# A change to a kernel

A Trainium2 kernel in raw Bass. Each change is traced through the code before it is run; then its result is given, and at the end why.

## The inputs

The reference program's inputs, by name, type and shape:

~~~text
r_num_feat1: float32 [512]
r_num_feat2: float32 [512]
r_score: float32 [512]
r_user_id: int32 [512]
r_cand_item_id: int32 [512]
r_cand_item_cat: int32 [512]
r_exp_item_id: int32 [512, 200]
r_exp_item_cat: int32 [512, 200]
r_ipv_item_id: int32 [512, 200]
r_ipv_item_cat: int32 [512, 200]
L0_rec_emb_item_id: float32 [12500, 64]
L0_rec_emb_item_cat: float32 [1000, 32]
L0_rec_emb_user: float32 [12500, 32]
L0_rec_att_w1: float32 [384, 96]
L0_rec_att_b1: float32 [96]
L0_rec_att_w2: float32 [96, 1]
L0_rec_att_b2: float32 [1]
L0_rec_fc1_w: float32 [322, 200]
L0_rec_fc1_b: float32 [200]
L0_rec_bn1_g: float32 [200]
L0_rec_bn1_b: float32 [200]
L0_rec_bn1_m: float32 [200]
L0_rec_bn1_v: float32 [200]
L0_rec_fc2_w: float32 [200, 80]
L0_rec_fc2_b: float32 [80]
L0_rec_bn2_g: float32 [80]
L0_rec_bn2_b: float32 [80]
L0_rec_bn2_m: float32 [80]
L0_rec_bn2_v: float32 [80]
L0_rec_fc3_w: float32 [80, 1]
L0_rec_fc3_b: float32 [1]
~~~

## The kernel

This version passes the check below. Parts that the changes do not touch are left out, as marked.

~~~python
from contextlib import ExitStack
import concourse.bass as bass
from concourse import mybir
ALU = mybir.AluOpType
ACT = mybir.ActivationFunctionType
F32 = mybir.dt.float32
I32 = mybir.dt.int32
F16 = mybir.dt.float16
BF16 = mybir.dt.bfloat16
U32 = mybir.dt.uint32
AX_X = mybir.AxisListType.X
P = 128
GB = 16
R = P // GB
SEQS = 2
UNITS = 4
Q = 32
HOT_TILES = (5, 4, 4, 4)
HOT_CHUNKS = len(HOT_TILES)
HOT = sum(HOT_TILES)
HALVES = 2
PER_HALF = HOT_CHUNKS // HALVES
CHUNK_AT = [sum(HOT_TILES[:c]) for c in range(HOT_CHUNKS + 1)]
HALF_AT = CHUNK_AT[::PER_HALF]
BN_EPS = 1e-05
def recommend(nc, num1, num2, score, user_id, cand_id, cand_cat, exp_id, exp_cat, ipv_id, ipv_cat,
# ... lines 27 to 29 left out
    B, L = exp_id.shape
    N_ITEM, D_ID = emb_item.shape
    N_CAT, D_CAT = emb_cat.shape
    N_USER, D_USER = emb_user.shape
    D = D_ID + D_CAT
    H1, H2 = fc2_w.shape
    HC = H1 // 2
    NG = B // GB
    NP = B // P
    T = L // R
    TT = 4
    TB = -(-T // TT)
    PIECES = D // Q
    PIECE = [(*divmod(i, P // Q), *divmod(i, PIECES)) for i in range(P // Q * PIECES)]
    ROUNDS = GB * PIECES * Q // P
# ... lines 45 to 47 left out
    assert N_CAT <= 1 << SHIFT and N_ITEM << SHIFT < 1 << 24 and T * R == L
    N_WEIGHTS = 23
    COLD = T - HOT
    CK = -(-N_CAT // P)
    TURNS = NG * SEQS // UNITS
    BLOCK_TURNS = TURNS // NP
    BANKS = UNITS * TB
    PRES = UNITS * NH
    PRE_RING = 3
    TURN_RING = 2 + PRE_RING
    BUILDS = UNITS * HALVES
    HOTS = UNITS * HOT_CHUNKS
    NQ = P // Q
    QB = GB // NQ
    assert QB == NQ and PIECES * Q == D
    CUTS = [0, 4, 6, 7, 8, 9, 11, 14, 18, T]
    with ExitStack() as ctx:
        def sb(name, shape, dt=F32):
            return ctx.enter_context(nc.sbuf_tensor(name, shape, dt))
        def ps(name, shape, dt=F32):
            return ctx.enter_context(nc.psum_tensor(name, shape, dt))
        def sem(name):
# ... lines 70 to 77 stand in the diff
        key = sb("key", [P, SEQS, L])
        MAX_ROUNDS = T + BLOCK_TURNS - 1
        sort_mem = sb("sort_mem", [P, SEQS * R * MAX_ROUNDS])
        ranked = sort_mem[:].rearrange("p (s r t) -> p s r t", s=SEQS, r=R)
        key2 = sort_mem[:, 0:SEQS * L].rearrange("p (s l) -> p s l", s=SEQS)
# ... lines 83 to 92 stand in the diff
        one_idx = sb("one_idx", [P, 3, NP], I32)
        cand_rows = sb("cand_rows", [P, NP, D])
        user_rows = sb("user_rows", [P, NP, D_USER])
        last_index = sb("last_index", [P, 1], I32)
        last_row = sb("last_row", [P, D_ID])
        last_rows = sb("last_rows", [P, T, D_ID])
        w1 = sb("w1", [D, 4, D])
        w_seq = sb("w_seq", [D, D])
        w_tgt = sb("w_tgt", [D, D])
        b2 = sb("b2", [P, 1])
        cand_t = sb("cand_t", [D, B])
        bias_q = sb("bias_q", [P, B // QB, PIECES])
        b1_w2 = sb("b1_w2", [D, 2])
        b1_w2_q = sb("b1_w2_q", [P, PIECES, 2])
        misc_t = sb("misc_t", [XM, B])
        pooled_t = [sb(f"pooled_t{s}", [D, B]) for s in range(SEQS)]
        sel = sb("sel", [P, GB])
        fold_sel = sb("fold_sel", [P, GB])
        w2_q = sb("w2_q", [P, PIECES, Q])
        cat_f = sb("cat_f", [P, CK, D_CAT])
        cat_rest = sb("cat_rest", [P, CK, D_CAT])
# ... lines 114 to 122 stand in the diff
        bias_g = [sb(f"bias_g{i}", [P, ROUNDS]) for i in range(2)]
        mix = [sb(f"mix{i}", [D, GB, D]) for i in range(2)]
        hot_ids = [sb(f"hot_ids{s}", [P, HOT * P], F16) for s in range(SEQS)]
        TILE_WORDS = CK * P // 2
        arena = sb("arena", [P, HOT * TILE_WORDS])
        one_hot = [arena[:, at * TILE_WORDS:end * TILE_WORDS].bitcast(BF16)
                   .rearrange("p (c x) -> p c x", c=CK) for at, end in zip(HALF_AT, HALF_AT[1:])]
        seq_t = [sb(f"seq_t{s}", [D, GB, L]) for s in range(SEQS)]
        hidden = [sb(f"hidden{s}", [P, ROUNDS, L]) for s in range(SEQS)]
        logits = [sb(f"logits{s}", [P, L]) for s in range(SEQS)]
        neg_max = [sb(f"neg_max{s}", [P, 1]) for s in range(SEQS)]
        exps = [sb(f"exps{s}", [P, L]) for s in range(SEQS)]
        total = [sb(f"total{s}", [P, 1]) for s in range(SEQS)]
        inv = [sb(f"inv{s}", [P, 1]) for s in range(SEQS)]
        probs = [sb(f"probs{s}", [P, T]) for s in range(SEQS)]
        spread = [sb(f"spread{s}", [P, T, GB]) for s in range(SEQS)]
        pooled_rows = sb("pooled_rows", [P, D])
        fc1_m = sb("fc1_m", [XM, H1])
        fc1_x = sb("fc1_x", [D, 3, H1])
# ... lines 142 to 144 left out
        bn2 = sb("bn2", [H2, 5, 1])
        bn1_w = sb("bn1_w", [HC, 4, 2])
        bn2_w = sb("bn2_w", [H2, 4, 1])
        fc3_bias = sb("fc3_bias", [1, 1])
        h1 = arena[0:HC, 0:2 * B].rearrange("h (c b) -> h c b", c=2)
        h2 = arena[0:H2, 2 * B:3 * B]
        fin = [sb("score_row", [1, B])[:], *(arena[0:1, k * B:(k + 1) * B] for k in range(3, 5)),
               sb("log_row", [1, B])[:], sb("mlp_row", [1, B])[:]]
        PARTS = [slice(0, B - GB), slice(B - GB, B)]
        turned = [ps(f"turned{i}", [P, TT * P]) for i in range(2)]
# ... lines 155 to 161 stand in the diff
        ids_loaded = sem("ids_loaded")
        ids_used = sem("ids_used")
        ones_loaded = sem("ones_loaded")
        weights_loaded = sem("weights_loaded")
        ident_set = sem("ident_set")
        step = sem("step")
        top_found = sem("top_found")
        top_cut = sem("top_cut")
# ... lines 170 to 177 stand in the diff
        one_ready = sem("one_ready")
        last_ready = sem("last_ready")
        last_filled = sem("last_filled")
        last_row_in = sem("last_row_in")
        one_gathered = sem("one_gathered")
        head_turned = sem("head_turned")
        head_copied = sem("head_copied")
# ... lines 185 to 192 stand in the diff
        hot_loaded = [sem(f"hot_loaded{u}") for u in range(UNITS)]
        slot_free = sem("slot_free")
        index_seen = sem("index_seen")
        tiles_known = sem("tiles_known")
        rows_seen = sem("rows_seen")
        mix_scaled = sem("mix_scaled")
        mix_ready = sem("mix_ready")
        group_set = sem("group_set")
        one_hot_ready = sem("one_hot_ready")
        hot_ready = sem("hot_ready")
        hot_summed = sem("hot_summed")
        turned_ready = sem("turned_ready")
        turned_read = sem("turned_read")
# ... lines 206 to 208 left out
        score_read = sem("score_read")
# ... lines 210 to 217 left out
        pooled_read = sem("pooled_read")
# ... lines 219 to 226 left out
        stored = sem("stored")
        block = ctx.enter_context(nc.Block())
        def nth(turn, n, each):
            return turn * each + (each + n + 1)
        def landed(turn, v):
            return turn * 16 + (v // UNITS + 1) * 16
        def landed_probs(turn, v):
            return (turn + v // UNITS + 1) * (16 * NQ)
        def group_of(turn, v):
            return turn * (UNITS // SEQS) + v // SEQS
# ... lines 237 to 243 stand in the diff
                    body(0, n, True, False)
                    start = 1
                if n < NP - 1:
                    with eng.Fori(start, stop) as turn:
                        body(turn, n, False, False)
                    next_block(n + 1)
                else:
                    with eng.Fori(start, stop - 1) as turn:
                        body(turn, n, False, False)
                    body(TURNS - 1, n, False, True)
        def load_columns(eng, dst, v, p):
            return eng.dma_start(dst, v.rearrange("(c p) -> p c", p=p), allow_slow_non_contiguous=True)
        @block.sync
        def _(sp):
            def load_ids(n):
                for s, (item, cat) in enumerate(((exp_id, exp_cat), (ipv_id, ipv_cat))):
                    sp.dma_start(raw_item[:, s], item[n * P:(n + 1) * P, :]).then_inc(ids_loaded, 16)
                    sp.dma_start(raw_cat[:, s], cat[n * P:(n + 1) * P, :]).then_inc(ids_loaded, 16)
# ... lines 262 to 266 left out
            load_columns(sp, b1_w2[:, 0:1], att_b1, D).then_inc(w, 16)
            sp.dma_start(b1_w2[:, 1:2], att_w2).then_inc(w, 16)
            sp.dma_start(b2[:], bass.AP(att_b2.tensor, 0, [[0, P], [1, 1]])).then_inc(w, 16)
# ... lines 270 to 273 left out
            sp.dma_start(fc1_x[:], fc1_w[XM:XM + 3 * D, :].rearrange("(k p) n -> p k n", k=3)).then_inc(w, 16)
# ... lines 275 to 277 left out
            sp.dma_start(fin[0], score.rearrange("(a n) -> a n", a=1)).then_inc(w, 16)
            for k, v in enumerate((fc1_b, bn1_g, bn1_b, bn1_m, bn1_v)):
                load_columns(sp, bn1[:, k], v, HC).then_inc(w, 16)
            for k, v in enumerate((fc2_b, bn2_g, bn2_b, bn2_m, bn2_v)):
                load_columns(sp, bn2[:, k], v, H2).then_inc(w, 16)
            full = N_CAT // P
            sp.dma_start(cat_f[:, 0:full], emb_cat[0:full * P, :].rearrange("(c p) d -> p c d", p=P)).then_inc(cat_loaded, 16)
            sp.wait_ge(cat_split, 1)
            sp.dma_start(cat_f[0:N_CAT - full * P, full], emb_cat[full * P:N_CAT, :]).then_inc(cat_loaded, 16)
            def load_index(turn, v):
                g, s = group_of(turn, v), v % SEQS
# ... lines 289 to 297 stand in the diff
                for q in range(NQ):
                    sp.dma_start(probs[v % SEQS][q * Q:(q + 1) * Q, :],
                                 exps[v % SEQS][q * Q:q * Q + QB, :].rearrange("b (r t) -> b r t", r=R))\
                        .then_inc(probs_moved[v % UNITS], 16)
            sp.wait_ge(ids_used, 1)
            load_ids(1)
# ... lines 304 to 310 stand in the diff
            load_ids(2)
            def body(turn, n_block, first, last):
                for u in range(UNITS):
                    if not (first and u == 0):
# ... lines 315 to 324 stand in the diff
                        sp.wait_ge(one_hot_ready, nth(turn, (u + 1) * HALVES - 1, BUILDS))
                        sp.sem_inc(slot_free, 1)
                        load_hot(turn, u + SEQS)
            def next_block(n):
                if n + 2 < NP:
                    sp.wait_ge(ids_used, n + 2)
                    load_ids(n + 2)
            turns(sp, body, next_block)
            move_probs(TURNS - 1, UNITS - 1)
            sp.wait_ge(out_ready, len(PARTS))
# ... lines 335 to 337 left out
        def _(pool):
            nc.gpsimd.memset(ident[:], 0.0).then_inc(ident_set, 1)
            nc.gpsimd.memset(sel[:], 1.0).then_inc(ident_set, 1)
            pool.wait_ge(ident_set, 2)
            nc.gpsimd.affine_select(out=ident[:], in_=ident[:], compare_op=ALU.not_equal, fill=1.0, base=0,
                                    pattern=[[-1, P]], channel_multiplier=1).then_inc(ident_set, 1)
            nc.gpsimd.affine_select(out=sel[:], in_=sel[:], compare_op=ALU.is_ge, fill=0.0, base=0,
                                    pattern=[[-R, GB]], channel_multiplier=1).then_inc(ident_set, 1)
            nc.gpsimd.iota(cat_no_i[:], pattern=[[P, CK]], base=0, channel_multiplier=1).then_inc(cat_numbered, 1)
            pool.wait_ge(ident_set, 4)
            nc.gpsimd.affine_select(out=sel[:], in_=sel[:], compare_op=ALU.is_ge, fill=0.0, base=R - 1,
                                    pattern=[[R, GB]], channel_multiplier=-1).then_inc(ident_set, 1)
            nc.gpsimd.memset(fold_sel[:], 0.0).then_inc(ident_set, 1)
            for q in range(NQ):
                pool.wait_ge(ident_set, 6 + q)
                nc.gpsimd.affine_select(out=fold_sel[:], in_=fold_sel[:], compare_op=ALU.not_equal, fill=1.0,
                                        base=-q * Q, pattern=[[-1, GB]], channel_multiplier=1).then_inc(ident_set, 1)
            def gather(dst, table, index, done):
                pool.indirect_dma_start(dst, None, table,
                                        bass.IndirectOffsetOnAxis(ap=index.bitcast(U32), axis=0)).then_inc(done, 16)
# ... lines 358 to 360 left out
            for n in range(NP):
                gather(cand_rows[:, n, 0:D_ID], emb_item, one_idx[:, 0, n:n + 1], one_gathered)
                gather(cand_rows[:, n, D_ID:D], emb_cat, one_idx[:, 1, n:n + 1], one_gathered)
                gather(user_rows[:, n], emb_user, one_idx[:, 2, n:n + 1], one_gathered)
            pool.wait_ge(last_filled, 1)
            def gather_cat(u, t, tiles_done=1):
                pool.indirect_dma_start(rows[u][:, t, D_ID:D], None, emb_cat,
                                        bass.IndirectOffsetOnAxis(ap=cats[u][:, t:t + 1].bitcast(U32), axis=0))\
                    .then_inc(gathered[u], 16 * tiles_done)
            def gather_tiles(u, c, count):
                lo = CUTS[c]
                if lo == T:
# ... lines 373 to 375 left out
                    for t in range(lo, CUTS[c + 1]):
                        gather(rows[u][:, t, 0:D_ID], emb_item, items[u][:, t:t + 1], gathered[u])
                    gather_tiles(u, c + 1, count)
                with pool.Else():
                    filled = min(T - lo, 15)
                    pool.dma_start(rows[u][:, lo:T, 0:D_ID], last_rows[:, lo:T, :]).then_inc(gathered[u], 16 * filled)
                    gather_cat(u, 0, 1 + T - lo - filled)
            pool.sem_inc(tiles_known, UNITS)
            pool.sem_inc(index_seen, UNITS)
            with pool.Fori(0, TURNS) as turn:
# ... lines 386 to 391 stand in the diff
                    gather_tiles(u, 0, count)
                    for t in range(1, COLD):
                        gather_cat(u, t)
        @block.vector
        def _(dve):
            steps = [0]
            def link(ins):
                steps[0] += 1
                ins.then_inc(step, 1)
                dve.wait_ge(step, steps[0])
# ... lines 402 to 404 left out
            last = v.tensor_scalar(last_index[:], key2[:, 0, 0:1], float(N_ITEM - 1), None, ALU.add)
            last.then_inc(last_ready, 1)
# ... lines 407 to 411 left out
            def rounds_before(n):
                return T + sum((stop - start) * rounds for start, stop, rounds in map(share, range(n - 1)))
            def make_keys(n):
# ... lines 415 to 424 left out
                dve.sem_inc(ids_used, 1)
            def sort_round(at, top):
                for s in range(SEQS):
                    if not isinstance(at, int) or at > 0:
                        dve.wait_ge(top_cut, at * SEQS + (s + 1 - SEQS))
                        dve.sem_inc(sort_wait, 1)
                    v.max(top(s), key[:, s, :]).then_inc(top_found, 1)
                for s in range(SEQS):
                    dve.wait_ge(top_found, at * SEQS + (s + 1))
                    dve.sem_inc(sort_wait, 1)
                    v.match_replace(key[:, s, :], top(s), key[:, s, :], -1.0).then_inc(top_cut, 1)
# ... lines 436 to 466 stand in the diff
            link(v.tensor_copy(cat_parts[:, :, 1], cat_rest[:]))
            link(v.tensor_tensor(cat_f[:], cat_rest[:], cat_parts[:, :, 1], ALU.subtract))
            v.tensor_copy(cat_parts[:, :, 2], cat_f[:]).then_inc(cat_split, 1)
            dve.wait_ge(cat_numbered, 1)
            link(v.tensor_copy(cat_no[:], cat_no_i[:]))
            dve.wait_ge(weights_loaded, 16 * N_WEIGHTS)
            v.tensor_tensor(w_seq[:], w1[:, 0], w1[:, 2], ALU.add).then_inc(head_copied, 1)
            v.tensor_tensor(w_tgt[:], w1[:, 1], w1[:, 2], ALU.subtract).then_inc(head_copied, 1)
            dve.wait_ge(head_turned, 1)
            v.tensor_copy(cand_t[:], turned[0][0:D, :]).then_inc(head_copied, 1)
            v.tensor_copy(misc_t[0:D_USER, :], turned[1][0:D_USER, :]).then_inc(head_copied, 1)
            dve.wait_ge(head_turned, 2)
            link(v.tensor_copy(b1_w2_q[:], turned[0][:, 0:PIECES * 2].rearrange("p (r k) -> p r k", k=2)))
            for r in range(PIECES):
                v.tensor_scalar(bias_q[:, :, r], misc_ps[:, r * (B // QB):(r + 1) * (B // QB)], b1_w2_q[:, r, 0:1], None,
# ... lines 482 to 486 left out
            v.memset(pool_ps, 0.0).then_inc(pool_cleared, 1)
# ... lines 488 to 500 left out
            for done, each in ((group_set, UNITS), (one_hot_ready, BUILDS), (hot_summed, HOTS),
                               (score_read, UNITS), (max_ready, UNITS), (inv_ready, UNITS), (probs_ready, UNITS),
                               (spread_ready, UNITS), (mix_scaled, UNITS // SEQS), (mix_ready, UNITS // SEQS)):
                dve.sem_inc(done, each)
            def body(turn, n_block, first, last):
                def mix_out(u):
                    i = u // SEQS
                    g = group_of(turn, u)
                    cand, bias, m = cand_g[i % 2], bias_g[i % 2], mix[i % 2]
                    dve.wait_ge(pre_read, nth(turn, (u + SEQS - UNITS) * NH - 1, PRES))
                    v.tensor_copy(cand[:], cand_t[:, bass.ds(g * GB, GB)]).then_inc(group_set, 1)
                    v.tensor_copy(bias[:], bias_q[:].rearrange("p f r -> p (f r)")[:, bass.ds(g * ROUNDS, ROUNDS)]).then_inc(group_set, 1)
                    dve.wait_ge(group_set, nth(turn, 2 * i + 1, UNITS))
                    v.tensor_tensor(m[:], w1[:, 3:4].broadcast_to([D, GB, D]),
                                    cand[:].rearrange("d (b o) -> d b o", o=1).broadcast_to([D, GB, D]),
                                    ALU.mult).then_inc(mix_scaled, 1)
                    dve.wait_ge(mix_scaled, nth(turn, i, UNITS // SEQS))
                    v.tensor_tensor(m[:], m[:],
                                    w_seq[:].rearrange("d (o n) -> d o n", o=1).broadcast_to([D, GB, D]),
                                    ALU.add).then_inc(mix_ready, 1)
                def one_hot_out(u, half, chunks=range(CK)):
                    if chunks[0] == 0:
                        if half == 0:
                            dve.wait_ge(hot_loaded[u % UNITS], landed(turn, u))
                        dve.wait_ge(hot_ready, nth(turn, (u - 1) * HOT_CHUNKS + (half + 1) * PER_HALF - 1, HOTS))
                    for k in chunks:
                        ins = v.tensor_scalar(one_hot[half][:, k, :],
                                              hot_ids[u % SEQS][:, HALF_AT[half] * P:HALF_AT[half + 1] * P],
                                              cat_no[:, k:k + 1], None, ALU.is_equal)
                    if chunks[-1] == CK - 1:
                        ins.then_inc(one_hot_ready, 1)
                def hot_sum(u, c):
                    n = u * HOT_CHUNKS + c
                    t, tiles = COLD + CHUNK_AT[c], HOT_TILES[c]
                    if c == 0:
                        dve.wait_ge(pooled_ready, nth(turn, u - UNITS, UNITS))
                    dve.wait_ge(hot_ready, nth(turn, n, HOTS))
                    v.tensor_reduce(rows[u % UNITS][:, t:t + tiles, D_ID:D],
                                    hot_ps[n % 2][:, 0:tiles * D].rearrange("p (t k d) -> p t d k", k=3, d=D_CAT),
                                    AX_X, ALU.add).then_inc(hot_summed, 1)
                def score_out(u):
                    s = u % SEQS
                    dve.wait_ge(score_ready, nth(turn, u, UNITS))
                    v.tensor_scalar(logits[s][:], score_ps, b2[:, 0:1], None, ALU.add).then_inc(score_read, 1)
                def max_out(u):
                    s = u % SEQS
                    dve.wait_ge(score_read, nth(turn, u, UNITS))
                    v.tensor_reduce(neg_max[s][:], logits[s][:], AX_X, ALU.max, negate=True).then_inc(max_ready, 1)
# ... lines 549 to 554 left out
                def spread_out(u):
# ... lines 556 to 558 left out
                    v.tensor_tensor(spread[s][:],
                                    probs[s][:].rearrange("p (t o) -> p t o", o=1).broadcast_to([P, T, GB]),
                                    sel[:].rearrange("p (o b) -> p o b", o=1).broadcast_to([P, T, GB]),
                                    ALU.mult).then_inc(spread_ready, 1)
                def hot_out(u, after, between, late):
# ... lines 564 to 568 left out
                    part = -(-CK // (HOT_CHUNKS - PER_HALF + 1))
                    for i in range(0, CK, part):
                        if after:
                            one_hot_out(u + 1, 0, range(i, min(i + part, CK)))
                        if i // part < HOT_CHUNKS - PER_HALF:
                            hot_sum(u, PER_HALF + i // part)
                start, stop, rounds = share(n_block)
# ... lines 576 to 578 left out
                def sort_rounds(slot):
                    for i in range(rounds):
                        if slots[i] == slot:
                            sort_round((turn - start) * rounds + (rounds_before(n_block + 1) + i),
# ... lines 583 to 587 left out
                for u in range(UNITS):
                    behind = not (first and u == 0)
                    if behind:
                        score_out(u - 1)
                        max_out(u - 1)
                    def late():
                        if u % SEQS == SEQS - 1:
                            mix_out(u + 1)
                        sort_rounds(2 * u + 1)
                    sort_rounds(2 * u)
                    if behind:
                        probs_out(u - 1)
                    if last and u == UNITS - 1:
                        spread_out(u - 1)
# ... lines 602 to 607 stand in the diff
                        .then_inc(tops_kept, 1)
                if last:
                    score_out(UNITS - 1)
                    max_out(UNITS - 1)
                    probs_out(UNITS - 1)
                    spread_out(UNITS - 1)
            def next_block(n):
                dve.wait_ge(tops_kept, share(n - 1)[1])
                finish_block(n, rounds_before(n + 1))
                if n + 1 < NP:
                    make_keys(n + 1)
            turns(dve, body, next_block)
            for k, cols in enumerate(PARTS):
                dve.wait_ge(fc_read, (6, 8)[k])
                v.tensor_tensor(fin[1][:, cols], fin[3][:, cols], fin[4][:, cols], ALU.subtract).then_inc(logit_ready, 1)
                dve.wait_ge(exp_ready, k + 1)
                link(v.tensor_scalar(fin[3][:, cols], fin[2][:, cols], 1.0, None, ALU.add))
                v.reciprocal(fin[1][:, cols], fin[3][:, cols]).then_inc(out_ready, 1)
        @block.scalar
# ... lines 627 to 643 stand in the diff
            store_block(0)
            for k, (w, n) in enumerate(((bn1_w, 1), (bn2_w, 3))):
                act.wait_ge(bn_ready, n)
                nc.scalar.activation(w[:, 1], w[:, 0], ACT.Sqrt).then_inc(root_ready, 1)
            act.wait_ge(score_step, 2)
            nc.scalar.activation(fin[3], fin[2], ACT.Ln).then_inc(score_step, 1)
            for done, each in ((pre_read, PRES), (exps_ready, UNITS), (turned_read, BANKS), (pooled_copied, UNITS),
                               (pooled_read, UNITS)):
                act.sem_inc(done, each)
            def body(turn, n_block, first, last):
                def turn_out(u, after_three):
                    act.wait_ge(pre_ready, nth(turn, (u - 2 + 1) * NH - 1, PRES))
                    for k in range(TB):
                        n = min(TT, T - k * TT)
                        act.wait_ge(turned_ready, nth(turn, u * TB + k, BANKS))
                        src = turn_ring[k % TURN_RING][:, 0:n * P].rearrange("d (t b r) -> d t b r", t=n, b=GB)
                        dst = seq_t[u % SEQS][:].rearrange("d b (r t) -> d t b r", r=R)[:, k * TT:k * TT + n]
                        nc.scalar.activation(dst, src, ACT.Copy).then_inc(turned_read, 1)
                        if k == TB - 1:
                            after_three()
                def relu_out(u):
# ... lines 665 to 667 left out
                    for k in range(NH):
                        n = u * NH + k
                        act.wait_ge(pre_ready, nth(turn, n, PRES))
                        for j in range(2):
                            r = 2 * k + j
                            ins = nc.scalar.activation(hidden[s][:, r, :], pre[k % PRE_RING][:, j, 0:L], ACT.Relu,
                                                       bias=bias_g[i][:, r:r + 1])
                        ins.then_inc(pre_read, 1)
# ... lines 676 to 680 left out
                def pool_copy(u):
                    act.wait_ge(pooled_ready, nth(turn, u, UNITS))
                    nc.scalar.activation(pooled_rows[:], pool_ps, ACT.Copy).then_inc(pooled_copied, 1)
                def fold_out(u):
                    act.wait_ge(folded, nth(turn, u, UNITS))
                    nc.scalar.activation(pooled_t[u % SEQS][:, bass.ds(group_of(turn, u) * GB, GB)],
                                         fold_ps, ACT.Copy).then_inc(pooled_read, 1)
# ... lines 688 to 694 left out
                if last:
# ... lines 696 to 699 left out
            def relu_1(cols, n):
                act.wait_ge(bn_ready, 4)
                for c in range(2):
                    act.wait_ge(fc_ready, n + c)
                    nc.scalar.activation(h1[:, c, cols], turned[c][0:HC, cols], ACT.Relu, bias=bn1_w[:, 3, c:c + 1],
# ... lines 705 to 709 left out
            def mlp_out(cols, n):
                act.wait_ge(fc_ready, n)
                nc.scalar.activation(fin[4][:, cols], misc_ps[0:1, cols], ACT.Identity, bias=fc3_bias[:, 0:1])\
# ... lines 713 to 716 left out
            turns(act, body, store_block)
            relu_2(PARTS[0], 3)
            relu_1(PARTS[1], 4)
            mlp_out(PARTS[0], 6)
            relu_2(PARTS[1], 7)
            exp_logit(0)
            mlp_out(PARTS[1], 8)
            exp_logit(1)
        @block.tensor
        def _(pe):
            mm = nc.tensor.matmul
            for done, each in ((rows_seen, UNITS), (hot_ready, HOTS), (turned_ready, BANKS), (pre_ready, PRES),
# ... lines 729 to 757 stand in the diff
                   cand_t[:].rearrange("d (f b) -> d b f", b=QB)[:, b], start=True, stop=True)
                ins = mm(turned[0][quad, 2 * r:2 * r + 2], ident[0:D, part], b1_w2[:], start=True, stop=True)
            ins.then_inc(head_turned, 1)
            pe.wait_ge(head_copied, 4 + PIECES)
            pe.wait_ge(pool_cleared, 1)
            pe.wait_ge(cat_split, 2)
            def body(turn, n_block, first, last):
                def hot(u, chunks):
                    for c in chunks:
                        n = u * HOT_CHUNKS + c
                        pe.wait_ge(hot_summed, nth(turn, n - 2, HOTS))
                        half = c // PER_HALF
                        pe.wait_ge(one_hot_ready, nth(turn, u * HALVES + half, BUILDS))
                        for t in range(HOT_TILES[c]):
                            column = (CHUNK_AT[c] - HALF_AT[half] + t) * P
                            for k in range(CK):
                                ins = mm(hot_ps[n % 2][:, t * D:(t + 1) * D], one_hot[half][:, k, column:column + P],
                                         cat_parts[:, k].rearrange("p k d -> p (k d)"), start=(k == 0), stop=(k == CK - 1))
                        ins.then_inc(hot_ready, 1)
                def turn_rows(u):
                    pe.wait_ge(gathered[u], (turn + 1) * (16 * (T + COLD)))
# ... lines 779 to 784 stand in the diff
                            if k * TT + j - COLD in CHUNK_AT:
                                c = CHUNK_AT.index(k * TT + j - COLD)
                                pe.wait_ge(hot_summed, nth(turn, u * HOT_CHUNKS + c, HOTS))
                            ins = nc.tensor.transpose(turn_ring[k % TURN_RING][:, j * P:(j + 1) * P], rows[u][:, k * TT + j, :],
                                                      ident[:])
                        ins.then_inc(turned_ready, 1)
                    pe.sem_inc(rows_seen, 1)
                def hide(u):
                    pe.wait_ge(turned_read, nth(turn, (u + 1) * TB - 1, BANKS))
                    pe.wait_ge(mix_ready, nth(turn, u // SEQS, UNITS // SEQS))
                    for k in range(NH):
                        n = u * NH + k
                        if k >= PRE_RING:
                            pe.wait_ge(pre_read, nth(turn, n - PRE_RING, PRES))
                        for j in range(2):
                            four, round_of_four = divmod(2 * k + j, PIECES)
                            for r, q, b, part in PIECE:
                                if r == round_of_four:
                                    b += four * QB
                                    ins = mm(pre[k % PRE_RING][q * Q:(q + 1) * Q, j, 0:L],
                                             mix[u // SEQS][:, b, part * Q:(part + 1) * Q], seq_t[u % SEQS][:, b, :],
                                             start=True, stop=True)
                        ins.then_inc(pre_ready, 1)
# ... lines 808 to 820 stand in the diff
                        ins = mm(pool_ps[q * Q:q * Q + GB, :], spread[u % SEQS][:, t, :], rows[u % UNITS][:, t, :],
                                 start=(t < NQ), stop=(t + NQ >= T))
                    ins.then_inc(pooled_ready, 1)
                def fold(u):
                    pe.wait_ge(pooled_copied, nth(turn, u, UNITS))
                    mm(fold_ps, pooled_rows[:], fold_sel[:], start=True, stop=True).then_inc(folded, 1)
                if first:
                    hot(0, range(HOT_CHUNKS))
                for u in range(UNITS):
                    behind = not (first and u == 0)
                    ahead = not (last and u == UNITS - 1)
                    turn_rows(u)
                    if ahead:
# ... lines 834 to 862 stand in the diff
                    o = turned[c][0:HC, cols]
                    mm(o, fc1_m[:, half], misc_t[:, cols], start=True, stop=False)
                    mm(o, fc1_x[:, 0, half], cand_t[:, cols], start=False, stop=False)
                    mm(o, fc1_x[:, 1, half], pooled_t[0][:, cols], start=False, stop=False)
                    mm(o, fc1_x[:, 2, half], pooled_t[1][:, cols], start=False, stop=True).then_inc(fc_ready, 1)
            def fc_2(cols):
                for c in range(2):
                    ins = mm(fc2_ps[:, cols], fc2[:, c], h1[:, c, cols], start=(c == 0), stop=(c == 1))
# ... lines 871 to 877 stand in the diff
            fc_1(PARTS[1])
            pe.wait_ge(fc_read, 3)
            fc_3(PARTS[0])
            pe.wait_ge(fc_read, 5)
            fc_2(PARTS[1])
            pe.wait_ge(fc_read, 7)
            fc_3(PARTS[1])
_INS = ['r_num_feat1', 'r_num_feat2', 'r_score', 'r_user_id', 'r_cand_item_id', 'r_cand_item_cat',
        'r_exp_item_id', 'r_exp_item_cat', 'r_ipv_item_id', 'r_ipv_item_cat',
        'L0_rec_emb_item_id', 'L0_rec_emb_item_cat', 'L0_rec_emb_user',
# ... lines 888 to 892 left out
def kernel(**inputs):
# ... lines 894 to 899 left out
    for name in _INS:
        a = _np.ascontiguousarray(inputs[name])
        arrays[f"in_{name}_dram"] = a
        args.append(nc.dram_tensor(f"in_{name}_dram", a.shape, _mybir.dt.from_np(a.dtype), kind="ExternalInput").ap())
    for i, (shape, dtype) in enumerate(_OUTS):
        dt = _mybir.dt.from_np(_np.dtype(dtype))
        args.append(nc.dram_tensor(f"out_{i}_dram", shape, dt, kind="ExternalOutput").ap())
# ... lines 907 to 909 left out
~~~

## The check

Each version is built for the chip and then run in the instruction-level simulator with its race detector on. The run must end, and the outputs must be finite and agree with the reference within bounds. A version can fail by a data race, a semaphore race, a deadlock, NaN or inf, wrong values, a read of memory that it has not written, or a refusal by the build. The simulator fills memory that was never written with NaN and refuses most reads of bytes that still belong to an earlier tile.

## Change 1, to the kernel above

~~~diff
--- before.py
+++ after.py
@@ -70,8 +70,8 @@
             return ctx.enter_context(nc.semaphore(name))
         item_d = nc.dram_tensor("sorted_items", (SEQS, B * R, T), I32, kind="Internal").ap()
         cat_d = nc.dram_tensor("sorted_cats", (SEQS, B * R, T), I32, kind="Internal").ap()
-        tiles_d = nc.dram_tensor("tiles_to_gather", (SEQS * NG, 1), I32, kind="Internal").ap()
-        hot_cat_d = nc.dram_tensor("hot_cats", (SEQS, NG, HOT, P), F16, kind="Internal").ap()
+        counts_d = nc.dram_tensor("tiles_to_gather", (SEQS, B), F32, kind="Internal").ap()
+        hot_cat_d = nc.dram_tensor("hot_cats", (NG, SEQS, HOT, P), F16, kind="Internal").ap()
         ident = sb("ident", [P, P])
         raw_item = sb("raw_item", [P, SEQS, L], I32)
         raw_cat = sb("raw_cat", [P, SEQS, L], I32)
@@ -83,10 +83,9 @@
         tops = sb("tops", [P, SEQS, R, -(-T // (BLOCK_TURNS - 1))])
         srt_item = sb("srt_item", [P, SEQS, L], I32)
         srt_cat = sb("srt_cat", [P, SEQS, L], I32)
-        srt_cat_f = sb("srt_cat_f", [P, SEQS, L])
+        hot_cat = sb("hot_cat", [P, SEQS, HOT, R], F16)
         in_range = sb("in_range", [P, SEQS, T])
         n_tiles = sb("n_tiles", [P, SEQS])
-        group_tiles = sb("group_tiles", [SEQS, P // GB], I32)
         one_id = sb("one_id", [P, 3, NP], I32)
         one_f = sb("one_f", [P, 3, NP])
         one_neg = sb("one_neg", [P, 3, NP])
@@ -114,9 +113,9 @@
         cat_parts = sb("cat_parts", [P, CK, 3, D_CAT], BF16)
         cat_no_i = sb("cat_no_i", [P, CK], I32)
         cat_no = sb("cat_no", [P, CK])
-        hot_cat = sb("hot_cat", [HOT, SEQS, P, R], F16)
         items = [sb(f"items{u}", [P, T], I32) for u in range(UNITS)]
         cats = [sb(f"cats{u}", [P, T], I32) for u in range(UNITS)]
+        counts = [sb(f"counts{u}", [1, GB]) for u in range(UNITS)]
         tiles = [sb(f"tiles{u}", [1, 1], I32) for u in range(UNITS)]
         rows = [sb(f"rows{u}", [P, T, D]) for u in range(UNITS)]
         cand_g = [sb(f"cand_g{i}", [D, GB]) for i in range(2)]
@@ -155,7 +154,8 @@
         pre = [ps(f"pre{i}", [P, 2, 256]) for i in range(PRE_RING)]
         turn_ring = [t[0:D, :] for t in turned] + [p[0:D].rearrange("d j l -> d (j l)") for p in pre]
         pool_bank = ps("pool_bank", [P, 512])
-        score_ps, pool_ps, fold_ps = pool_bank[:, 0:L], pool_bank[:, 256:256 + D], pool_bank[0:D, 384:384 + GB]
+        pool_ps, fold_ps = pool_bank[:, 0:D], pool_bank[0:D, 256:256 + GB]
+        score_ps = pre[PRE_RING - 1][:, 0, 0:L]
         hot_ps = [ps(f"hot_ps{i}", [P, 512]) for i in range(2)]
         misc_ps = hot_ps[0]
         fc2_ps = turn_ring[2][0:H2, :]
@@ -170,8 +170,7 @@
         tops_kept = sem("tops_kept")
         sort_wait = sem("sort_wait")
         ranked_ready = sem("ranked_ready")
-        tiles_turned = sem("tiles_turned")
-        tiles_ready = sem("tiles_ready")
+        tiles_counted = sem("tiles_counted")
         stored_ids = sem("stored_ids")
         stored_hot = [sem(f"stored_hot{n}") for n in range(NP)]
         pool_cleared = sem("pool_cleared")
@@ -185,8 +184,6 @@
         cat_loaded = sem("cat_loaded")
         cat_split = sem("cat_split")
         cat_numbered = sem("cat_numbered")
-        hot_turned = sem("hot_turned")
-        hot_copied = sem("hot_copied")
         index_loaded = [sem(f"index_loaded{u}") for u in range(UNITS)]
         gathered = [sem(f"gathered{u}") for u in range(UNITS)]
         probs_moved = [sem(f"probs_moved{u}") for u in range(UNITS)]
@@ -237,7 +234,7 @@
         def share(n):
             start, stop = max(0, n * BLOCK_TURNS - 1), (n + 1) * BLOCK_TURNS - 1
             return (start, stop, -(-T // (stop - start))) if n < NP - 1 else (start, TURNS, 0)
-        def turns(eng, body, next_block):
+        def turns(eng, body, next_block=lambda n: None):
             for n in range(NP):
                 start, stop, _ = share(n)
                 if n == 0:
@@ -289,9 +286,9 @@
                 done = index_loaded[v % UNITS]
                 sp.dma_start(items[v % UNITS][:], item_d[s, bass.ds(g * P, P), :]).then_inc(done, 16)
                 sp.dma_start(cats[v % UNITS][:], cat_d[s, bass.ds(g * P, P), :]).then_inc(done, 16)
-                sp.dma_start(tiles[v % UNITS][:], tiles_d[bass.ds(g + s * NG, 1), :]).then_inc(done, 16)
+                sp.dma_start(counts[v % UNITS][:], counts_d[s:s + 1, bass.ds(g * GB, GB)]).then_inc(done, 16)
             def load_hot(turn, v):
-                sp.dma_start(hot_ids[v % SEQS][:], hot_cat_d[v % SEQS, bass.ds(group_of(turn, v), 1), :, :]
+                sp.dma_start(hot_ids[v % SEQS][:], hot_cat_d[bass.ds(group_of(turn, v), 1), v % SEQS, :, :]
                              .rearrange("g t x -> g (t x)").broadcast_to([P, HOT * P])).then_inc(hot_loaded[v % UNITS], 16)
             def move_probs(turn, v):
                 sp.wait_ge(probs_ready, nth(turn, v, UNITS))
@@ -304,7 +301,7 @@
             sp.wait_ge(stored_ids, 16 * 3)
             for v in range(UNITS):
                 load_index(0, v)
-            sp.wait_ge(stored_hot[0], 16 * 2)
+            sp.wait_ge(stored_hot[0], 16 * (P // GB))
             for v in range(SEQS):
                 load_hot(0, v)
             sp.wait_ge(ids_used, 2)
@@ -315,10 +312,10 @@
                         move_probs(turn, u - 1)
                     if u == 0:
                         sp.wait_ge(stored_ids, 16 * 3 * (n_block + 1))
-                        sp.wait_ge(stored_hot[n_block], 16 * 2)
+                        sp.wait_ge(stored_hot[n_block], 16 * (P // GB))
                     if not last:
                         sp.wait_ge(rows_seen, nth(turn, u, UNITS))
-                        sp.wait_ge(tiles_known, nth(turn, u, UNITS))
+                        sp.wait_ge(tiles_counted, nth(turn, u, UNITS))
                         sp.sem_inc(slot_free, 1)
                         load_index(turn, u + UNITS)
                     if not last or u + SEQS < UNITS:
@@ -386,6 +383,7 @@
                 for u in range(UNITS):
                     pool.wait_ge(pooled_ready, nth(turn, u - UNITS, UNITS))
                     pool.wait_ge(index_loaded[u], (turn + 1) * 48)
+                    pool.wait_ge(tiles_counted, nth(turn, u, UNITS))
                     pool.sem_inc(index_seen, 1)
                     count = pool.value_load(tiles[u][0:1, 0:1], min_val=0, max_val=T)
                     pool.sem_inc(tiles_known, 1)
@@ -436,31 +434,28 @@
             def finish_block(n, rounds):
                 if n > 0:
                     dve.wait_ge(stored_ids, 16 * 3 * n)
-                    dve.wait_ge(stored_hot[n - 1], 16 * 2)
-                    dve.wait_ge(hot_turned, n * SEQS * 2)
+                    dve.wait_ge(stored_hot[n - 1], 16 * (P // GB))
                 dve.wait_ge(top_cut, rounds * SEQS)
                 link(v.tensor_scalar(in_range[:], ranked[:, :, 0, 0:T], float(1 << SHIFT), None, ALU.is_ge))
                 v.reduce_sum(n_tiles[:], in_range[:], AX_X).then_inc(ranked_ready, 1)
                 item, cat = srt_item[:], srt_cat[:]
                 link(v.tensor_copy(item.rearrange("p s (r t) -> p s r t", r=R), ranked[:, :, :, 0:T]))
                 link(v.tensor_scalar(cat, item, (1 << SHIFT) - 1, None, ALU.bitwise_and))
-                v.tensor_copy(srt_cat_f[:], cat).then_inc(ranked_ready, 1)
+                v.tensor_copy(hot_cat[:], cat.rearrange("p s (r t) -> p s t r", r=R)[:, :, COLD:T]).then_inc(ranked_ready, 1)
                 link(v.tensor_scalar(item, item, SHIFT, None, ALU.logical_shift_right))
                 v.tensor_scalar(item, item, -1.0, float(N_ITEM - 1), ALU.mult, ALU.add).then_inc(ranked_ready, 1)
-                dve.wait_ge(tiles_turned, n + 1)
-                v.tensor_reduce(group_tiles[:], misc_ps[0:SEQS, 0:P].rearrange("a (g b) -> a g b", b=GB),
-                                AX_X, ALU.max).then_inc(tiles_ready, 1)
-                for s in range(SEQS):
-                    for h in range(2):
-                        dve.wait_ge(hot_turned, (n * SEQS + s) * 2 + h + 1)
-                        half = slice(h * (R // 2), (h + 1) * (R // 2))
-                        v.tensor_copy(hot_cat[:, s, :, half].rearrange("t x r -> t r x"),
-                                      turned[h][0:HOT, :].rearrange("t (r x) -> t r x", x=P)).then_inc(hot_copied, 1)
+            def count_out(turn, v):
+                dve.wait_ge(index_loaded[v % UNITS], landed(turn, v - UNITS) * 3)
+                dve.wait_ge(tiles_known, nth(turn, v - UNITS, UNITS))
+                nc.vector.tensor_reduce(tiles[v % UNITS][:], counts[v % UNITS][:], AX_X, ALU.max).then_inc(tiles_counted, 1)
             make_keys(0)
             for t in range(T):
                 sort_round(t, lambda s: ranked[:, s, :, t])
             finish_block(0, T)
             make_keys(1)
+            dve.sem_inc(tiles_counted, UNITS)
+            for u in range(UNITS):
+                count_out(0, u)
             dve.wait_ge(cat_loaded, 32)
             link(v.tensor_copy(cat_parts[:, :, 0], cat_f[:]))
             link(v.tensor_tensor(cat_rest[:], cat_f[:], cat_parts[:, :, 0], ALU.subtract))
@@ -602,6 +597,8 @@
                     else:
                         hot_out(u + 1, not (last and u == UNITS - 2),
                                 (lambda: spread_out(u - 1)) if behind else (lambda: None), late)
+                    if not last:
+                        count_out(turn, u + UNITS)
                 if rounds:
                     dve.wait_ge(top_found, ((turn - start + 1) * rounds + rounds_before(n_block + 1)) * SEQS)
                     v.tensor_copy(ranked[:, :, :, bass.ds((turn - start) * rounds, rounds)], tops[:, :, :, 0:rounds])\
@@ -627,17 +624,14 @@
         def _(act):
             def store_block(n):
                 done = stored_hot[n]
-                groups = slice(n * (P // GB), (n + 1) * (P // GB))
                 act.wait_ge(ranked_ready, 3 * n + 3)
                 for src, dst in ((srt_item, item_d), (srt_cat, cat_d)):
                     act.dma_start(dst.rearrange("s (n p r) t -> n p s (r t)", p=P, r=R)[n], src[:]).then_inc(stored_ids, 16)
-                act.wait_ge(tiles_ready, n + 1)
-                act.dma_start(tiles_d.rearrange("(s g) o -> s (g o)", s=SEQS)[:, groups], group_tiles[:])\
+                act.dma_start(counts_d.rearrange("s (n p) -> n p s", p=P)[n], n_tiles[:], allow_slow_non_contiguous=True)\
                     .then_inc(stored_ids, 16)
-                act.wait_ge(hot_copied, (n + 1) * SEQS * 2)
-                for s in range(SEQS):
-                    act.dma_start(hot_cat_d[s, groups].rearrange("g t x -> t g x"),
-                                  hot_cat[:, s].rearrange("t (g b) r -> t g (b r)", b=GB)).then_inc(done, 16)
+                for g in range(P // GB):
+                    act.dma_start(hot_cat_d[n * (P // GB) + g].rearrange("s t (b r) -> b (s t) r", r=R),
+                                  hot_cat[g * GB:(g + 1) * GB].rearrange("b s t r -> b (s t) r")).then_inc(done, 16)
             act.wait_ge(last_row_in, 16)
             nc.scalar.activation(last_rows[:], last_row[:].rearrange("p (o d) -> p o d", o=1).broadcast_to([P, T, D_ID]),
                                  ACT.Copy).then_inc(last_filled, 1)
@@ -729,29 +723,12 @@
                                (score_ready, UNITS), (pooled_ready, UNITS), (folded, UNITS)):
                 pe.sem_inc(done, each)
             pe.wait_ge(ident_set, 10)
-            def turn_block(n):
-                pe.wait_ge(ranked_ready, 3 * n + 1)
-                nc.tensor.transpose(misc_ps[0:SEQS, 0:P], n_tiles[:], ident[:]).then_inc(tiles_turned, 1)
-                pe.wait_ge(ranked_ready, 3 * n + 2)
-                for s in range(SEQS):
-                    for h in range(2):
-                        k = (n * SEQS + s) * 2 + h
-                        if k >= 2:
-                            pe.wait_ge(hot_copied, k - 1)
-                        for j in range(R // 2):
-                            r = h * (R // 2) + j
-                            ins = nc.tensor.transpose(turned[h][0:HOT, j * P:(j + 1) * P],
-                                                      srt_cat_f[:, s, r * T + COLD:(r + 1) * T], ident[:])
-                        ins.then_inc(hot_turned, 1)
-            turn_block(0)
-            pe.wait_ge(hot_copied, SEQS * 2)
             pe.wait_ge(one_gathered, 16 * 3 * NP)
             for n in range(NP):
                 nc.tensor.transpose(turned[0][0:D, n * P:(n + 1) * P], cand_rows[:, n, :], ident[:])
                 ins = nc.tensor.transpose(turned[1][0:D_USER, n * P:(n + 1) * P], user_rows[:, n, :], ident[:])
             ins.then_inc(head_turned, 1)
             pe.wait_ge(head_copied, 4)
-            pe.wait_ge(tiles_ready, 1)
             for r, q, b, part in PIECE:
                 quad, part = slice(q * Q, (q + 1) * Q), slice(part * Q, (part + 1) * Q)
                 mm(misc_ps[quad, r * (B // QB):(r + 1) * (B // QB)], w_tgt[:, part],
@@ -779,6 +756,8 @@
                     pe.wait_ge(turned_read, nth(turn, u * TB - 1, BANKS))
                     pe.wait_ge(pre_read, nth(turn, u * NH - 1, PRES))
                     for k in range(TB):
+                        if k == TURN_RING - 1:
+                            pe.wait_ge(score_read, nth(turn, u - 1, UNITS))
                         if k >= TURN_RING:
                             pe.wait_ge(turned_read, nth(turn, u * TB + k - TURN_RING, BANKS))
                         for j in range(min(TT, T - k * TT)):
@@ -808,13 +787,13 @@
                 def score(u):
                     pe.wait_ge(pre_read, nth(turn, (u + 1) * NH - 1, PRES))
                     pe.wait_ge(score_read, nth(turn, u - 1, UNITS))
-                    pe.wait_ge(pooled_read, nth(turn, u - 1, UNITS))
                     for r in range(PIECES):
                         for q in range(NQ):
                             ins = mm(score_ps[q * Q:(q + 1) * Q, :], w2_q[:, r], hidden[u % SEQS][:, q * PIECES + r, :],
                                      start=(r == 0), stop=(r == PIECES - 1))
                     ins.then_inc(score_ready, 1)
                 def pool_rows(u):
+                    pe.wait_ge(pooled_read, nth(turn, u - 1, UNITS))
                     pe.wait_ge(spread_ready, nth(turn, u, UNITS))
                     for t in range(T):
                         q = t % NQ
@@ -834,29 +813,20 @@
                         hot(u + 1, range(1))
                     hide(u)
                     if ahead:
-                        hot(u + 1, range(1, 2))
+                        hot(u + 1, range(1, HOT_CHUNKS - 1))
                     if behind:
                         pool_rows(u - 1)
                     if ahead:
-                        hot(u + 1, range(2, HOT_CHUNKS - 1))
+                        hot(u + 1, range(HOT_CHUNKS - 1, HOT_CHUNKS))
+                    score(u)
                     if behind:
                         fold(u - 1)
-                    if ahead:
-                        hot(u + 1, range(HOT_CHUNKS - 1, HOT_CHUNKS))
-                    score(u)
                 if last:
                     pe.wait_ge(pooled_read, nth(turn, UNITS - SEQS - 1, UNITS))
                     pe.wait_ge(turned_read, nth(turn, BANKS - 1, BANKS))
                     fc_1(PARTS[0])
                     pool_rows(UNITS - 1)
                     fold(UNITS - 1)
-            def next_block(n):
-                turn = share(n - 1)[1] - 1
-                pe.wait_ge(hot_summed, nth(turn, (UNITS + 1) * HOT_CHUNKS - 1, HOTS))
-                pe.wait_ge(turned_read, nth(turn, BANKS - 1, BANKS))
-                turn_block(n)
-                pe.wait_ge(tiles_ready, n + 1)
-                pe.wait_ge(hot_copied, (n + 1) * SEQS * 2)
             def fc_1(cols):
                 for c in range(2):
                     half = slice(c * HC, (c + 1) * HC)
@@ -871,7 +841,7 @@
                 ins.then_inc(fc_ready, 1)
             def fc_3(cols):
                 mm(misc_ps[0:1, cols], fc3[:], h2[:, cols], start=True, stop=True).then_inc(fc_ready, 1)
-            turns(pe, body, next_block)
+            turns(pe, body)
             pe.wait_ge(fc_read, 2)
             fc_2(PARTS[0])
             pe.wait_ge(pooled_read, UNITS + NG * SEQS)
~~~

### Trace

1. The diff in order.
   - DRAM: `tiles_d` becomes `counts_d` (SEQS, B) F32; `hot_cat_d` becomes (NG, SEQS, HOT, P).
   - SBUF: `srt_cat_f` and `group_tiles` go; `hot_cat` becomes [P, SEQS, HOT, R] F16; `counts{u}` [1, GB] F32 is new.
   - PSUM: `pool_ps` and `fold_ps` move inside `pool_bank`; `score_ps` moves to `pre[2][:, 0, 0:L]`.
   - Semaphores: `tiles_turned`, `tiles_ready`, `hot_turned`, `hot_copied` go; `tiles_counted` is new.
   - SP: loads `counts`, waits `16 * (P // GB)` for the hot stores, and waits on `tiles_counted` before `load_index`.
   - Pool: gains a `tiles_counted` wait before `value_load`.
   - DVE: `finish_block` writes `hot_cat` directly; `count_out` is new, called four times in the head and once per unit in the body.
   - ACT: `store_block` issues two id stores, one counts store, eight hot stores.
   - PE: `turn_block` and `next_block` go; `turn_rows` gains a `score_read` wait; the `pooled_read` wait moves to `pool_rows`; `fold` follows `score`.

2. Stores. ACT waits `ranked_ready` 3n+3, and DVE makes three increments per block: after `n_tiles`, after `hot_cat`, and after the last `item`. Stored ids are 3 DMAs, 48 per block, which matches `16 * 3`. Hot stores are P//GB = 8 DMAs, 128, which matches SP and `finish_block`. The source of each hot DMA is 16 partitions with dim 0 as the partition, then (s t), then r; the destination has the same b, (s t), r shape. Both counts agree.

3. Does block 1 overwrite `n_tiles` or `hot_cat` while block 0 is still being stored? `finish_block(1)` waits `stored_ids` 48 and `stored_hot[0]` 128, covering all eleven DMAs. Closed.

4. `hot_cat` layout: `cat` viewed "s (r t) -> s t r" and cut at COLD:T gives [P, SEQS, HOT, R], the buffer's shape. The preceding write of `cat` is through `link`, which waits for completion. The reload flattens (t x) with x = (b r), matching the destination pattern. No fault here.

5. PSUM: `pool_ps`, 0:D, and `fold_ps`, 256:272, share a bank, so ordering between engines is needed. `fold(u)` waits `pooled_copied(u)`, so ACT has finished reading `pool_ps`. `pool_rows(u)` waits `pooled_read(u-1)`, so ACT has finished `fold_ps`. `pool_cleared` orders the memset. Each pool group has four quadrants whose first matmuls (t < NQ) carry start, and the Trainium skill page on PSUM says the bits are cleared per bank and quadrant. The fold starts only after pooling ends. Closed.

6. `score_ps` in pre[2]. Before `score(u)`, PE waits `pre_read(u, NH-1)`, so all ReLU reads are over. The next PE writer of that bank is `turn_rows(u+1)` with k = 4, ring entry 4 = pre[2]. The new wait at `k == TURN_RING - 1` = 4 is `score_read(nth(turn, u-1))`, evaluated for unit u+1 as score u. Entries 0 to 3 are other banks. Then `hide(u+1)` follows on PE and waits `turned_read`. At u = 0, `nth(turn, -1, 4)` = 4·turn+4, the previous turn's last score, and at turn 0 the initial 4. Closed.

7. Order `score(u)` then `fold(u-1)`: `pool_rows(u-1)` still precedes both, and ACT's copy needs only `pooled_ready(u-1)`. `score` needs hidden data from `relu_out`. ACT's order inside the body is left out, so no cycle is asserted.

8. The new handshake. `tiles_counted` starts at 4 by `dve.sem_inc(tiles_counted, UNITS)`, and count v raises it to v+5. Pool at turn 0, u = 0 waits nth = 5: after `count_out(0, 0)`. SP waits 5 before reloading `counts[0]`, so the reload cannot pass the earlier read. `tiles[0]` is rewritten by `count_out(0, 4)` after `tiles_known` ≥ nth(0, 0, 4) = 5, and Pool increments `tiles_known` from 4 to 5 after its load. The write-after-read directions are sound.

9. Now read-after-write on `counts`: does DVE wait for the load? The line is `dve.wait_ge(index_loaded[v % UNITS], landed(turn, v - UNITS) * 3)` with `landed(turn, v) = turn * 16 + (v // UNITS + 1) * 16`. For the head call `count_out(0, 0)`: v − UNITS = −4, −4 // 4 = −1, so the value is 0·16 + 0·16 = 0, times 3 = 0. For u = 3, −1 // 4 = −1, again 0. The wait passes at once, whereas the first load raises `index_loaded[0]` from 0 to 48. Pool's own wait for the same load is `(turn + 1) * 48` = 48 at turn 0, which confirms no initial credit. Its three DMAs are items, cats, counts.

10. Could another wait cover it? The second wait in the head is `tiles_known` ≥ nth(0, −4+u, 4) = u+1, met by Pool's `sem_inc(tiles_known, UNITS)`, issued without regard to `counts` loads. Program order before it on DVE is `finish_block(0, T)`, `make_keys(1)` and `sem_inc`. `finish_block(0)` has no store wait as n = 0. SP meanwhile must see `stored_ids` 48 from ACT's DRAM stores before it issues `load_index(0, 0)`. Nothing makes DVE wait for SP's counts DMA. `make_keys` is partly left out, but it ends by increasing `ids_used`, and its data is the raw ids.

11. Middle trip: turn 5, u = 1 calls `count_out(5, 5)`, waiting `landed(5, 1) * 3` = (80+16)·3 = 288. That is the count of the load for turn 5, already consumed. The load for turn 6 reaches 336. SP issues it after `rows_seen` nth(5, 1), independently of DVE's read, so this `index_loaded` wait does not order the read after the DMA write of `counts[1]` either. On the last trips (`not last`) the offset is the same, one load behind.

12. What follows in the first case: `counts[0]` is either unwritten (NaN) when DVE reads it or being written. The DMA write and the vector read of the same 64 bytes have no semaphore path either way. The Trainium skill page on DMA says only the full completion count means the data has landed, and here DVE waits for none of it.

13. Weighing. Stores, layouts, PSUM placement and the reuse directions close. The fault is the `v - UNITS` in the `index_loaded` wait, certain from `count_out(0, 0)` on every schedule. The forecast is a data race on `counts`; a report of an unwritten read, if DVE runs ahead of the load, is the second possibility.

Verdict before the run: it fails with a data race (chance of passing: 4 in 100).

### Result

The version read memory that it had not written, or went out of bounds.

~~~text
RuntimeError: Attempt to read data for sbuf tensor counts0 (id: 53) accessed memory that's uninitialized
~~~

## Trying a fix

Step 9 found this fault, and step 11 the same offset inside the loop. The message's `counts0` is `counts[0]`, read by `count_out(0, 0)` with a wait for 0 where its load raises `index_loaded[0]` to 48. The uninitialized read is step 13's second possibility.

~~~diff
--- before.py
+++ after.py
@@ -446,5 +446,5 @@
                 v.tensor_scalar(item, item, -1.0, float(N_ITEM - 1), ALU.mult, ALU.add).then_inc(ranked_ready, 1)
             def count_out(turn, v):
-                dve.wait_ge(index_loaded[v % UNITS], landed(turn, v - UNITS) * 3)
+                dve.wait_ge(index_loaded[v % UNITS], landed(turn, v) * 3)
                 dve.wait_ge(tiles_known, nth(turn, v - UNITS, UNITS))
                 nc.vector.tensor_reduce(tiles[v % UNITS][:], counts[v % UNITS][:], AX_X, ALU.max).then_inc(tiles_counted, 1)
~~~

The head now waits for 48, and the body for 48 * (turn + 2), exactly what `load_index(turn, u + UNITS)` completes. The `tiles_known` wait keeps its offset, since it guards reuse of `tiles`. The longer wait could close a cycle, but SP needs only `tiles_counted` of the earlier unit. The remaining risk is a fault hidden behind the first, likely in the ACT order that is left out around `fold`. Chance of passing: 91 in 100.

The patched version passed the check.

The pass confirms that waiting for the counts load closes the fault in the head; the patched version was not run on a chip. It cures the fault, keeps the change and adds no needless order. The forecast's "SP needs only `tiles_counted`" is false: `sp.wait_ge(rows_seen, nth(turn, u, UNITS))`, among other waits, also precedes `load_index`. Its remark on ACT's order guessed at left-out lines.

## Why change 1 failed

A consumer must be ordered after the load that it reads, and the Trainium skill page on DMA says that only the full increment means landed data. Before the change, DVE read no reloaded counts, and Pool waited `(turn + 1) * 48` before reading `tiles`. On a chip the reduce could take leftover bytes, and Pool would use the result as the number of tiles to gather.

The trace in hindsight. Steps 9 to 11 found the cause. What needs correction is step 13's ranking, which put "a data race on `counts`" first and the unwritten read second, after step 12 had left the two open. Step 12's either-or is also incomplete: with no order between them, the load could as well have landed before the read.

It did not compare how far each queue had to go. Step 10 already held part of the comparison: SP cannot issue the load until `sp.wait_ge(stored_ids, 16 * 3)`, behind three of ACT's stores, which themselves wait for `ranked_ready` 3 from DVE. DVE goes on through `make_keys(1)`, which is partly left out, to `count_out(0, 0)` with no printed wait on those stores. `counts0` has no earlier writer, so a read that gets ahead meets uninitialized bytes. The lack of order is real, but the likelier symptom on the first trip was the unwritten read. The trace named no second fault, and the run of the patched version showed none.

To carry over. When a consumer of a DMA-loaded buffer waits by a formula, evaluate it for the first trip and for a middle one: unless another wait already covers the load that is read, it must reach that load's full count, and a threshold of 0 is no wait. If the buffer has no earlier writer and its load sits behind stores that the reader does not wait for, an unwritten read is a likely report on the first trip.
